# A change to a kernel

A Trainium2 kernel in raw Bass. Each change is traced through the code before it is run; then its result is given, and at the end why.

## The inputs

From the reference program:

~~~python
kernel_name = 'mk_perceiver_d1_seqx_r4_1b7396'
~~~

The reference program's inputs, by name, type and shape:

~~~text
x: float32 [4, 256, 256]
ctx_1024: float32 [4, 4096, 256]
mask_BxS2_bk0: bool [4, 4096]
L0_xattn_g1: float32 [256]
L0_xattn_b1: float32 [256]
L0_xattn_g2: float32 [256]
L0_xattn_b2: float32 [256]
L0_xattn_Wq: float32 [256, 1024]
L0_xattn_Wkv: float32 [256, 2048]
L0_xattn_Wout: float32 [1024, 256]
L0_attn_Qw: float32 [256, 256]
L0_attn_Kw: float32 [256, 256]
L0_attn_Vw: float32 [256, 256]
L0_ffn_wqkv: float32 [2, 256, 1536]
L0_ffn_q_scale: float32 [2, 64]
L0_ffn_k_scale: float32 [2, 64]
L0_ffn_wo: float32 [2, 512, 256]
L0_ffn_ln_g: float32 [2, 256]
L0_ffn_ln_b: float32 [2, 256]
L0_ffn_w1: float32 [2, 256, 1364]
L0_ffn_b1: float32 [2, 1364]
L0_ffn_w2: float32 [2, 682, 256]
L0_ffn_b2: float32 [2, 256]
~~~

## The kernel

This version passes the check below. Parts that the changes do not touch are left out, as marked.

~~~python
import math
from contextlib import ExitStack
import numpy as np
import concourse.bass as bass
from concourse import mybir
F32 = mybir.dt.float32
F32R = mybir.dt.float32r
I32 = mybir.dt.int32
U8 = mybir.dt.uint8
ALU = mybir.AluOpType
ACT = mybir.ActivationFunctionType
X_AXIS = mybir.AxisListType.X
P = 128
# ... lines 14 to 16 left out
B, L, D = 4, 256, 256
CTX = 4096
H, DH = 16, 64
CH = 128
NCH = CTX // CH
KB = 2 * CH
PAIRS = NCH // 2
KC = D // P
# ... lines 25 to 27 left out
GU = 2 * QT
TILES = B * QT
ITEMS = 1 + NCH
LAST_AT = NCH
SLOT_AT = NCH + 1
COUNT_AT = SLOT_AT + PAIRS + 1
PLAN = COUNT_AT + 2
FINISH_BUFFER = (0, 1, 1, 0)
LH, LDH, LI = 8, 64, 512
HID = 682
HB = 6
DEPTH = 2
def split_product(pe, out, stationary, moving, first, last):
    (s_hi, s_lo), (m_hi, m_lo) = stationary, moving
    pe.matmul(out, s_hi, m_hi, start=first, stop=False)
    pe.matmul(out, s_hi, m_lo, start=False, stop=False)
    return pe.matmul(out, s_lo, m_hi, start=False, stop=last)
KINDS = {"latents": 2, "pair": 2, "half": 1}
def cross_stage(nc, t, sems, args):
    names = (
        "raw_loaded", "pen_loaded", "pen_ready", "q_done", "q_hi", "q_ready", "state_zero",
        "stats_done", "var", "std", "rstd_done", "z_ready", "z_turned", "wide", "x_hi", "x_ready",
        "k_done", "k_hi", "k_ready", "v_done", "v_ready",
# ... lines 51 to 59 stand in the diff
    wk = [w[:, :, 0:H * DH] for w in t.wkv]
    wv = [w[:, :, H * DH:2 * H * DH] for w in t.wkv]
    def counts(eng, b):
# ... lines 63 to 73 stand in the diff
            with eng.Fori(0, count) as i:
                body(eng.snap(loads + b + 1 + i), b, "pair", "pair", i, loads + i + 2)
            m = eng.snap(loads + b + 1 + count)
            body(m, b, "half", "pair", count, None, final)
            return eng.snap(m + 1), loads + count + 2
        body(0, 0, "latents", None, 0, 1)
        if before:
            before()
        eng.wait_ge(s["plan_done"], 1)
        with eng.Fori(0, B - 1) as b:
            m, loads = rest(b, False)
            body(m, b + 1, "latents", "half", 0, loads)
        m, _ = rest(B - 1, True)
        body(m, B, None, "half", 0, None)
# ... lines 88 to 94 stand in the diff
        if j < 0:
            return None if prev is None else (m - 1, j + NG, KINDS[prev])
        return None
    with nc.Block() as block:
        @block.sync
        def _(sp):
            rows = args["x"].rearrange("b (t p) d -> p (b t) d", p=P)
            wkv = args["L0_xattn_Wkv"].rearrange("(k p) n -> p k n", p=P)
            sp.dma_start(t.mask_cols[:], args["mask_BxS2_bk0"].rearrange("b (c k) -> (b c) k", k=CH)).then_inc(s["mask_loaded"], 16)
            sp.dma_start(t.x[:, 0:QT, :], rows[:, 0:QT, :]).then_inc(s["first_x_loaded"], 16)
            sp.dma_start(t.ident[:], args["ident"]).then_inc(s["ident_loaded"], 16)
            sp.dma_start(t.wq_raw[:], args["L0_xattn_Wq"].rearrange("(k p) n -> p k n", p=P)).then_inc(s["wq_loaded"], 16)
            sp.dma_start(t.wkv_raw[:, :, key_cols], wkv[:, :, key_cols]).then_inc(s["wk_loaded"], 16)
            sp.dma_start(t.wkv_raw[:, :, value_cols], wkv[:, :, value_cols]).then_inc(s["wv_loaded"], 16)
            sp.dma_start(t.x[:, QT:TILES, :], rows[:, QT:TILES, :]).then_inc(s["x_loaded"], 16)
            sp.dma_start(t.wout_raw[:], args["L0_xattn_Wout"].rearrange("(k p) n -> p k n", p=P)).then_inc(s["wout_loaded"], 16)
            sp.wait_ge(s["plan_rows"], 1)
            sp.dma_start(t.plan_flat[0:1, :].rearrange("p (b c) -> p b c", b=B), t.plan_rows[:]).then_inc(s["plan_moved"], 16)
            sp.wait_ge(s["plan_done"], 1)
            with sp.Fori(0, B) as b:
                count, loads = counts(sp, b)
                def load(m, keys):
                    sp.wait_ge(s["z_ready"], m)
                    for k, key in enumerate(keys):
                        sp.dma_start(t.raw[:, 0, k, :], tokens[bass.ds(key, CH), :]).then_inc(s["raw_loaded"], 16)
# ... lines 120 to 123 left out
                def first_key(at):
# ... lines 125 to 129 left out
        def _(pe):
# ... lines 131 to 159 left out
            def scores(m, g, kts):
                width = kts * P
                if g % 2 == 0:
                    pe.wait_ge(s["k_ready"], 4 * m + g // 2 + 1)
                pe.wait_ge(s["s_read"], 8 * m + g + 1)
                for qt in range(QT):
                    for q, k, first, end in ((t.qh, t.kh, True, False), (t.qh, t.kl, False, False), (t.ql, t.kh, False, True)):
                        for o, rows in enumerate((slice(0, DH), slice(DH, P))):
                            last = pe.matmul(t.s_ps[g % 2][:, QT * o + qt, 0:width], q[rows, g, qt * P:(qt + 1) * P],
                                             k[rows, g, 0:width], start=first, stop=end)
                last.then_inc(s["s_done"], 1)
# ... lines 171 to 199 left out
            def output_projection(b, qt):
                for k in range(8):
                    last = split_product(pe, t.s_ps[1 - qt][:, 0, :], [o[:, k, qt * P:(qt + 1) * P] for o in t.ot],
                                         [w[:, k, :] for w in t.wout], k == 0, k == 7)
                last.then_inc(s["out_done"], 1)
            def projections(m, b, kind, j, final):
                kts = KINDS[kind]
                if j == 0:
# ... lines 208 to 218 stand in the diff
                    project_values(1, 1)
                elif j == 3:
                    pe.wait_ge(s["v_ready"], 4 * m + 2)
                    project_values(2, 3 - kts)
                elif j == 4:
                    if not final:
# ... lines 225 to 238 left out
                elif j == 7 and not final:
                    pe.wait_ge(s["k_ready"], 4 * m + 5)
                    project_keys(1, KB)
                    if kind == "half":
                        pe.wait_ge(s["q_ready"], 4 * b + 5)
                        query(b + 1, 1, False)
            def body(m, b, kind, prev, i, loads, final=False):
                finish = kind is None or (kind == "latents" and prev == "half")
                for j in range(NG if kind else 7):
                    if kind:
                        if kind == "latents" and j % 2 == 0:
                            pe.wait_ge(s["q_ready"], 4 * b + j // 2 + 1)
                        if finish and j in (2, 3, 5, 6):
                            pe.wait_ge(s["ot_lo"], 4 * b - 4 + {2: 1, 3: 2, 5: 3, 6: 4}[j])
                        if finish and j == 7:
# ... lines 254 to 260 stand in the diff
                    if finish and j in (1, 2, 4, 5):
                        u = {1: 0, 2: 1, 4: 2, 5: 3}[j]
                        if u % 2 == 0:
                            pe.wait_ge(s["o_norm"], 2 * b - 2 + u // 2 + 1)
                        if kind:
                            pe.wait_ge(s["s_read"], 8 * m + j + 2)
# ... lines 267 to 269 left out
                    if finish and j == 6:
# ... lines 271 to 281 left out
                    now = at_step(m, kind, prev, j - 3)
                    if now:
                        weighted_values(*now)
                    if kind and j == 3 and not final:
                        pe.wait_ge(s["v_ready"], 4 * m + (3 if KINDS[kind] == 2 else 4))
                        turn_tokens(m + 1)
                if kind == "half" and not final:
                    pe.wait_ge(s["k_ready"], 4 * m + 6)
                    query(b + 1, 2, False)
# ... lines 291 to 312 stand in the diff
            def query_hi(b, u, first):
                act.wait_ge(s["q_done"], 4 * b + u + 1)
                act.activation(t.qh[:, 2 * u:2 * u + 2, :].rearrange("p m n -> p (m n)"), query_bank(u, first)[:], ACT.Copy
                               ).then_inc(s["q_hi"], 1)
            def deviations(m):
                act.wait_ge(s["var"], m + 1)
# ... lines 319 to 342 left out
            def store_turned(m, g, kts):
# ... lines 344 to 347 left out
                act.activation(t.pt[g % 2][:, 0:count, 0:kts, :], t.turn[0][:].rearrange("p (u k q) -> p u k q", u=count, k=kts),
                               ACT.Copy).then_inc(s["pt_ready"], 3 - kts)
            def store_values(m, u, told):
                act.wait_ge(s["v_done"], 4 * m + u + told)
                act.activation(value_part(u), t.proj[:].rearrange("p (h d) -> p h d", h=NG), ACT.Copy).then_inc(s["v_ready"], told)
            def store_output(b, u):
                act.wait_ge(s["o_turned"], 4 * b - 4 + u + 1)
                act.activation(t.ot[0][:, 2 * u:2 * u + 2, :].rearrange("p k n -> p (k n)"),
                               t.s_ps[FINISH_BUFFER[u]][:, 0:2, :].rearrange("p u n -> p (u n)"), ACT.Copy).then_inc(s["ot_hi"], 1)
            def body(m, b, kind, prev, i, loads, final=False):
                finish = kind is None or (kind == "latents" and prev == "half")
                for j in range(NG if kind else 6):
# ... lines 360 to 364 left out
                    if kind:
# ... lines 366 to 385 left out
                        elif j == 6 and not final:
                            keys_hi(m + 1, 0, KB)
                            if kind == "half":
                                query_hi(b + 1, 0, False)
                        elif j == 7 and not final:
                            keys_hi(m + 1, 1, KB)
                            if kind == "half":
                                query_hi(b + 1, 1, False)
# ... lines 394 to 400 stand in the diff
            def first_deviations(tiles, value):
                act.wait_ge(s["latents_step"], 5 * value - 3)
# ... lines 403 to 431 stand in the diff
            walk(act, body)
        @block.gpsimd
        def _(pool):
            def body(m, b, kind, prev, i, loads, final=False):
                for g in range(NG if kind else 0):
                    cols = slice(GU * g, GU * (g + 1))
                    if prev is None and g == 0:
                        pool.wait_ge(s["state_zero"], 1)
                    if prev == "half" and g % 4 == 0:
                        pool.wait_ge(s["o_norm"], 2 * b - 2 + g // 4 + 1)
                    pool.wait_ge(s["alpha_ready"], 8 * m + g + 1)
                    if prev is not None:
# ... lines 444 to 460 stand in the diff
            dve.memset(t.v[:, :, :, DH:DH + 1], 1.0).then_inc(s["x_added"], 2)
            dve.memset(t.mask8[:, 1, :], 0)
            dve.memset(t.pen[:], 0.0).then_inc(s["pen_ready"], 1)
            dve.memset(t.mstate[:], -BIG).then_inc(s["state_set"], 1)
            dve.memset(t.eps[:], EPS)
            def slot_of(buffer, slot):
# ... lines 467 to 472 stand in the diff
                last.then_inc(s["latents_step"], 1)
                dve.wait_ge(s["latents_step"], 5 * value - 4)
                for k in tiles:
                    last = dve.bn_aggr(t.x_mv[:, k, :], t.x_stats[:, k, :])
                last.then_inc(s["latents_step"], 1)
            def latents_normed(tiles, value):
                dve.wait_ge(s["latents_step"], 5 * value - 1)
                for k in tiles:
                    last = dve.tensor_scalar(t.raw[:, 1 + k // QT, k % QT, :], t.x[:, k, :], t.x_mv[:, k, 0:1], t.x_rstd[:, k:k + 1],
                                             ALU.subtract, ALU.mult)
                last.then_inc(s["latents_step"], 1)
# ... lines 484 to 506 left out
            def tokens_lo(m):
                dve.wait_ge(s["x_hi"], m + 1)
                dve.tensor_tensor(t.xt[1][:], t.wide[:], t.xt[0][:].bitcast(F32), ALU.subtract).then_inc(s["x_ready"], 1)
            def keys_lo(m, u, width):
                dve.wait_ge(s["k_hi"], 4 * m + u + 1)
                dve.tensor_tensor(t.kl[:, 2 * u:2 * u + 2, 0:width], t.proj[:].rearrange("p (m n) -> p m n", m=2)[:, :, 0:width],
                                  t.kh[:, 2 * u:2 * u + 2, 0:width].bitcast(F32), ALU.subtract).then_inc(s["k_ready"], 1)
            def query_lo(b, u, first):
                dve.wait_ge(s["q_hi"], 4 * b + u + 1)
                hi, lo = (q[:, 2 * u:2 * u + 2, :].rearrange("p m n -> p (m n)") for q in (t.qh, t.ql))
                dve.tensor_tensor(lo, query_bank(u, first)[:], hi.bitcast(F32), ALU.subtract).then_inc(s["q_ready"], 1)
            def penalties(b, kind, i, loads):
# ... lines 519 to 524 left out
                dve.tensor_scalar(t.pen[:], t.mask8[:, bass.ds(slot, 1), :].rearrange("p o n -> p (o n)"), -1.0, BIG,
                                  ALU.add, ALU.mult).then_inc(s["pen_ready"], 1)
            def maxima(m, g, kts):
                cols, width = slice(GU * g, GU * (g + 1)), kts * P
# ... lines 529 to 542 left out
                dve.tensor_scalar(t.mbias[:, cols], t.mnew[:, cols], -0.125, None, ALU.mult).then_inc(s["bias_ready"], 1)
                dve.wait_ge(s["bias_ready"], 8 * m + g + 1)
                dve.tensor_copy(t.mstate[:, cols], t.mnew[:, cols])
            def store_turned(m, g, kts):
# ... lines 547 to 551 left out
                dve.tensor_copy(t.pt[g % 2][:, 2:4, :, :].rearrange("p u k q -> p (u k q)"), t.turn[1][:]).then_inc(s["pt_ready"], 1)
            def add_output(m, g, kts):
                cols = slice(GU * g, GU * (g + 1))
                dve.wait_ge(s["pv_done"], 8 * m + g + 1)
                dve.wait_ge(s["rescaled"], 8 * m + g + 1)
                dve.tensor_tensor(t.o[:, cols, :], t.o[:, cols, :], t.pv_ps[:], ALU.add).then_inc(s["o_added"], 1)
            def normalise_output(m, b, half):
                cols = slice(half * H, (half + 1) * H)
                dve.wait_ge(s["o_added"], 8 * m - 4 + 4 * half)
                dve.reciprocal(t.inv[:, cols], t.o[:, cols, DH]).then_inc(s["inverse"], 1)
                dve.wait_ge(s["inverse"], 2 * b - 2 + half + 1)
                dve.tensor_tensor(t.onorm[:, :, half * 512:(half + 1) * 512].rearrange("p q (h d) -> p h q d", h=NG),
                                  t.o[:, cols, 0:DH].rearrange("p (h q) d -> p h q d", q=QT),
                                  t.inv[:, cols].rearrange("p (h q) -> p h q", q=QT).unsqueeze(3).broadcast_to([P, NG, QT, DH]),
                                  ALU.mult).then_inc(s["o_norm"], 1)
            def output_lo(b, u):
                dve.wait_ge(s["ot_hi"], 4 * b - 4 + u + 1)
                out, hi = (o[:, 2 * u:2 * u + 2, :].rearrange("p k n -> p (k n)") for o in (t.ot[1], t.ot[0]))
                dve.tensor_tensor(out, t.s_ps[FINISH_BUFFER[u]][:, 0:2, :].rearrange("p u n -> p (u n)"), hi.bitcast(F32),
                                  ALU.subtract).then_inc(s["ot_lo"], 1)
            def add_result(b, qt):
                dve.wait_ge(s["out_done"], 2 * b - 2 + qt + 1)
                x = t.x[:, bass.ds(b * QT - QT + qt, 1), :].rearrange("p o n -> p (o n)")
                dve.tensor_tensor(x, x, t.s_ps[1 - qt][:, 0, :], ALU.add).then_inc(s["x_added"], 1)
            def body(m, b, kind, prev, i, loads, final=False):
                finish = kind is None or (kind == "latents" and prev == "half")
# ... lines 578 to 583 left out
                for j in range(NG if kind else 6):
# ... lines 585 to 623 left out
                        normalised(m + 1, slot)
                    elif j == 5:
                        tokens_lo(m + 1)
                    elif j == 7:
                        penalties(b, kind, i, loads)
                    if prev is None and j == 1:
                        dve.wait_ge(s["x_loaded"], 16)
# ... lines 631 to 674 stand in the diff
                for b in range(1, B):
                    dve.scalar_tensor_tensor(out=flat[:, b, PLAN - 1:PLAN], in0=flat[:, b - 1, PLAN - 1:PLAN], scalar=1.0,
                                             in1=flat[:, b - 1, COUNT_AT:COUNT_AT + 1], op0=ALU.add, op1=ALU.add).then_inc(s["plan_rows"], 1)
# ... lines 678 to 700 stand in the diff
            walk(dve, body)
def split_blocks(w, k, cols):
    return [part[:, k, cols] for part in w]
def load_parameters(sp, nc, t, s, args):
    def load(dst, src):
        t.param_loads += 1
        sp.dma_start(dst, src).then_inc(s["params_loaded"], 16)
    t.param_loads = 0
    load(t.rot_cos[:], args["rot_cos"])
    load(t.rot_sin[:], args["rot_sin"])
# ... lines 711 to 724 left out
def attend_stage(nc, t, sems, ws, args):
# ... lines 726 to 729 left out
    with nc.Block() as block:
        @block.sync
        def _(sp):
            for k, name in enumerate("QKV"):
                sp.dma_start(t.w_raw[k][:], args[f"L0_attn_{name}w"].rearrange("(k p) n -> p k n", p=P)).then_inc(s["w_loaded"], 16)
            sp.dma_start(t.causal[:], args["causal"]).then_inc(s["mask_loaded"], 16)
# ... lines 736 to 795 left out
        def _(act):
            act.wait_ge(s["var"], 1)
            act.activation(t.std[:], t.mv[:, :, 1], ACT.Sqrt, bias=t.eps[:]).then_inc(s["std"], 1)
            for k in range(3):
                act.wait_ge(s["w_loaded"], 48)
                act.activation(t.w[k][0][:], t.w_raw[k][:], ACT.Copy).then_inc(s["w_hi"], 1)
            for a in range(4):
                half, kc = a // 2, a % 2
                act.wait_ge(s["turned"], a + 1)
                act.activation(t.xt[0][:, kc, half * 512:half * 512 + 512], t.bank[a][:], ACT.Copy).then_inc(s["xt_hi"], 1)
# ... lines 806 to 822 left out
        def _(dve):
            step = [0]
            def then(ins):
                step[0] += 1
                ins.then_inc(s["step"], 1)
                dve.wait_ge(s["step"], step[0])
# ... lines 829 to 839 left out
            for k in range(3):
                dve.wait_ge(s["w_hi"], k + 1)
                dve.tensor_tensor(t.w[k][1][:], t.w_raw[k][:], t.w[k][0][:].bitcast(F32), ALU.subtract).then_inc(s["w_ready"], 1)
            for a in range(4):
                half, kc = a // 2, a % 2
                dve.wait_ge(s["xt_hi"], a + 1)
                hi, lo = (x[:, kc, half * 512:half * 512 + 512] for x in t.xt)
                dve.tensor_tensor(lo, t.bank[a][:], hi.bitcast(F32), ALU.subtract).then_inc(s["xt_ready"], 1)
            for c in range(8):
                half, which, mt = c // 4, c % 4 // 2, c % 2
                dve.wait_ge(s["qk_hi"], c + 1)
                hi, lo = (x[:, mt, half * 512:half * 512 + 512] for x in (t.qt, t.kt)[which])
                dve.tensor_tensor(lo, t.bank[(4 + c) % 8][:], hi.bitcast(F32), ALU.subtract).then_inc(s["qk_ready"], 1)
# ... lines 853 to 856 left out
            dve.wait_ge(s["mask_loaded"], 16)
# ... lines 858 to 882 left out
def weight_pieces(t, args, l):
# ... lines 884 to 886 left out
    pieces = [(f"wqkv{w}", [([part[:, :, w * LI:(w + 1) * LI] for part in t.wqkv + t.wqkv_raw], wqkv[:, :, w * LI:(w + 1) * LI])]) for w in range(3)]
    pieces.append(("wo", [([part[:] for part in t.wo + t.wo_raw], args["L0_ffn_wo"][l].rearrange("(k p) n -> p k n", p=P))]))
    for c in range(3):
        cols = slice(c * 256, min((c + 1) * 256, HID))
# ... lines 891 to 898 left out
def load_piece(sp, s, piece):
    name, blocks = piece
    for (hi, lo, raw), weight in blocks:
        sp.dma_start(raw, weight).then_inc(s[f"{name}_loaded"], 16)
def split_piece(pool, s, piece, l):
    name, blocks = piece
    at = SPLIT_ORDER.index((name, l))
    pool.wait_ge(s[f"{name}_loaded"], 16 * PIECE_LOADS[name] * (l + 1))
    for (hi, lo, raw), weight in blocks:
# ... lines 908 to 910 left out
    for (hi, lo, raw), weight in blocks:
# ... lines 912 to 917 left out
def transformer_stage(nc, t, sems, ws, args, out):
# ... lines 919 to 931 left out
    def w_ready(eng, name, u):
        eng.wait_ge(s["w_split"], 2 * SPLIT_ORDER.index((name, u // B)) + 2)
    keys_of = ((0, slice(0, P), slice(0, P)), (1, slice(P, 3 * P), slice(0, L)))
    second = dict(weight_pieces(t, args, 1))
    with nc.Block() as block:
# ... lines 937 to 981 left out
        def _(pool):
# ... lines 983 to 993 left out
            def hidden_lo(u, k):
                pool.wait_ge(s["u_hi"], count(6, u, k))
                pool.tensor_tensor(t.u[1][:, k, :], t.hidden[k % 2][:], t.u[0][:, k, :].bitcast(F32), ALU.subtract).then_inc(s["u_ready"], 1)
# ... lines 997 to 1035 left out
        def _(pe):
# ... lines 1037 to 1056 left out
            def scores(u, p):
                at = PAIRS_OF * u + p
                if p == 0:
                    pe.wait_ge(s["c_ready"], count(4, u, 3))
                if at:
                    pe.wait_ge(s["s_read"], at)
                qh, ql, kh, kl = t.heads[u % 2]
                for q, cols, keys in keys_of:
                    for a, k, first, end in ((qh, kh, True, False), (qh, kl, False, False), (ql, kh, False, True)):
                        for o, rows in enumerate((slice(0, LDH), slice(LDH, P))):
                            last = pe.matmul(t.s[o][:, cols], a[rows, p, q * P:(q + 1) * P], k[rows, p, keys], start=first, stop=end)
                last.then_inc(s["s_done"], 1)
# ... lines 1069 to 1112 left out
            def edge(u, bank):
                pe.wait_ge(s["edge_row"], u + 1)
                pe.matmul(bank[:, 0:1], t.ones[:], t.edge[:], start=True, stop=True).then_inc(s["edge_done"], 1)
# ... lines 1116 to 1293 left out
        def _(act):
# ... lines 1295 to 1313 left out
            def store_tile(u, i, w, bank):
# ... lines 1315 to 1319 left out
                else:
                    if u >= 2:
                        act.wait_ge(s["pv_done"], count(4, u - 2, 3))
                    act.activation(t.v[:, (2 * u + i) % 4, :, 0:LDH], bank[:].rearrange("p (h d) -> p h d", h=LH), ACT.Copy).then_inc(s["qkv_copied"], 1)
# ... lines 1324 to 1354 left out
            def store_turned(u, p):
# ... lines 1356 to 1359 left out
                act.activation(t.pt[0][:].rearrange("p k q -> p (k q)"), t.turn[0][:, 0:3 * P], ACT.Copy).then_inc(s["pt_act"], 1)
            def output_hi(u, q, bank):
# ... lines 1362 to 1364 left out
                act.activation(t.ot[0][:].rearrange("p k n -> p (k n)"), bank[:], ACT.Copy).then_inc(s["ot_hi"], 1)
# ... lines 1366 to 1371 left out
            def wide_hi(u):
# ... lines 1373 to 1375 left out
                act.activation(t.xm[0][:], t.wide[:], ACT.Copy).then_inc(s["xm_hi"], 1)
# ... lines 1377 to 1382 left out
            def hidden_hi(u, k):
# ... lines 1384 to 1386 left out
                act.activation(t.u[0][:, k, :], t.hidden[k % 2][:], ACT.Copy).then_inc(s["u_hi"], 1)
# ... lines 1388 to 1471 left out
        def _(dve):
            def low_part(lo, full, hi):
                return dve.tensor_tensor(lo, full, hi.bitcast(F32), ALU.subtract)
            def latents_lo(u, bank):
                dve.wait_ge(s["x_hi"], u + 1)
                low_part(t.xt[1][:].rearrange("p (k n) -> p k n", k=KC)[:, :, 0:L], bank[:].rearrange("p (k n) -> p k n", k=KC),
                         t.xt[0][:].rearrange("p (k n) -> p k n", k=KC)[:, :, 0:L]).then_inc(s["x_ready"], 1)
# ... lines 1479 to 1498 left out
            def rotate_sum(u, i):
                dve.wait_ge(s["products"], count(2, u, i))
                dve.tensor_tensor(t.rot[i][:], t.rot[i][:], t.sin_part[:], ALU.add).then_inc(s["summed"], 1)
            def scale_keys(u, i):
# ... lines 1503 to 1506 left out
                dve.tensor_tensor(k_view, k_view, t.k_inv[:].unsqueeze(2).broadcast_to([P, LH, LDH]), ALU.mult).then_inc(s["rotated"], 1)
            def heads_lo(u, i, w, bank):
                dve.wait_ge(s["c_hi"], count(4, u, 2 * i + w))
                hi, lo = (t.heads[u % 2][2 * w + part][:, :, i * P:(i + 1) * P] for part in range(2))
                low_part(lo, bank[:].rearrange("p (k n) -> p k n", k=4), hi).then_inc(s["c_ready"], 1)
# ... lines 1512 to 1530 left out
            def store_turned(u, p):
# ... lines 1532 to 1535 left out
                dve.tensor_copy(t.pt[1][:].rearrange("p k q -> p (k q)"), t.turn[1][:, 0:3 * P]).then_inc(s["pt_dve"], 1)
            def normalise(u, p):
# ... lines 1538 to 1543 left out
                dve.tensor_tensor(t.o[:].rearrange("p q (h d) -> p q h d", h=LH)[:, :, 2 * p:2 * p + 2, :], t.pv[:, :, :, 0:LDH],
                                  t.inv[:].unsqueeze(3).broadcast_to([P, QT, 2, LDH]), ALU.mult).then_inc(s["o_ready"], 1)
            def output_lo(u, q, bank):
                dve.wait_ge(s["ot_hi"], count(2, u, q))
                lo, hi = (o[:].rearrange("p k n -> p (k n)") for o in (t.ot[1], t.ot[0]))
                low_part(lo, bank[:], hi).then_inc(s["ot_lo"], 1)
            def add_output(u, q, bank):
                tile = 2 * (u % B) + q
                dve.wait_ge(s["e_done"], count(2, u, q))
                dve.tensor_tensor(t.y[:, tile, :], t.y[:, tile, :], bank[:, 0:D], ALU.add).then_inc(s["e_added"], 1)
# ... lines 1554 to 1568 left out
            def spread(u):
# ... lines 1570 to 1602 left out
            def wide_lo(u):
                dve.wait_ge(s["xm_hi"], u + 1)
                low_part(t.xm[1][:], t.wide[:], t.xm[0][:]).then_inc(s["xm_ready"], 1)
            def gate(u, k, bank):
# ... lines 1607 to 1609 left out
                dve.scalar_tensor_tensor(out=t.hidden[k % 2][:], in0=bank[:, 0:L], scalar=t.b1[:, u // B, 0, k:k + 1],
                                         in1=t.gelu[k % 2][:], op0=ALU.add, op1=ALU.mult).then_inc(s["gated"], 1)
            def add_down(u, q, bank):
# ... lines 1613 to 1616 left out
                dve.tensor_tensor(t.y[:, tile, :], t.y[:, tile, :], bank[:, 0:D], ALU.add).then_inc(s["y_ready"], 1)
# ... lines 1618 to 1724 left out
def latent_stages(nc, t, sem_maker, args, out):
    with ExitStack() as outer:
        def keep(name, shape, dt=F32):
            return outer.enter_context(nc.sbuf_tensor(f"f_{name}", shape, dt))
        def kept_parts(name, shape):
            hi = keep(f"{name}_hi", shape, F32R)
            with nc.sbuf_tensor(f"f_{name}_raw", shape, F32) as raw:
# ... lines 1732 to 1740 left out
        with ExitStack() as ctx:
            def sb(name, shape, dt=F32):
                return ctx.enter_context(nc.sbuf_tensor(f"a_{name}", shape, dt))
            def parts(name, shape):
                return [sb(f"{name}_{part}", shape, F32R) for part in ("hi", "lo")]
# ... lines 1746 to 1754 left out
            attend_stage(nc, t, sem_maker(ctx, "att"), ws, args)
        with ExitStack() as ctx:
            def sb(name, shape, dt=F32):
                return ctx.enter_context(nc.sbuf_tensor(f"f_{name}", shape, dt))
            def parts(name, shape):
                return [sb(f"{name}_{part}", shape, F32R) for part in ("hi", "lo")]
# ... lines 1761 to 1784 left out
            t.ones, t.edge = sb("ones", [1, P]), sb("edge", [1, 1])
            t.zero, t.log8, t.tick_dve = sb("zero", [P, 1]), sb("log8", [P, 1]), sb("tick_dve", [P, 2])
            t.s, t.turn = ([ctx.enter_context(nc.psum_tensor(f"f_{n}{k}", [P, 512], F32)) for k in range(2)] for n in ("s", "turn"))
            t.pv = ctx.enter_context(nc.psum_tensor("f_pv", [P, QT, 2, LDH + 1], F32))
            t.g = [ctx.enter_context(nc.psum_tensor(f"f_g{k}", [P, 512], F32)) for k in range(3)]
            transformer_stage(nc, t, sem_maker(ctx, "ffn"), ws, args, out)
def program(nc, args, out):
    with ExitStack() as whole:
# ... lines 1793 to 1795 left out
        def sem_maker(ctx, prefix):
            return lambda name: ctx.enter_context(nc.semaphore(f"{prefix}_{name}"))
# ... lines 1798 to 1800 left out
        with ExitStack() as ctx:
            def sb(name, shape, dt=F32):
                return ctx.enter_context(nc.sbuf_tensor(name, shape, dt))
            def parts(name, shape):
                return [sb(f"{name}_{part}", shape, F32R) for part in ("hi", "lo")]
            def split(name, shape):
                hi = sb(f"{name}_hi", shape, F32R)
                with nc.sbuf_tensor(f"{name}_raw", shape, F32) as raw:
                    pass
                return [hi, sb(f"{name}_lo", shape, F32R)], raw
            (t.wkv, t.wkv_raw), (t.wq, t.wq_raw) = split("wkv", [P, KC, 2 * H * DH]), split("wq", [P, KC, H * DH])
            t.wout, t.wout_raw = split("wout", [P, 8, D])
# ... lines 1813 to 1824 stand in the diff
            t.pen = sb("pen", [P, KB])
            t.tick = sb("tick", [P, 3])
            t.stats, t.mv, t.std, t.rstd = sb("stats", [P, 2, 6]), sb("mv", [P, 2, 2]), sb("std", [P, 2]), sb("rstd", [P, 2])
            t.qh, t.ql = (sb(n, [P, NG, L], F32R) for n in ("qh", "ql"))
            t.kh, t.kl = (sb(n, [P, NG, KB], F32R) for n in ("kh", "kl"))
            t.v = sb("v", [P, KT, H, DH + 1])
# ... lines 1831 to 1833 left out
            t.mstate, t.mnew, t.mdiff, t.mbias, t.alpha, t.inv = (
                sb(n, [P, H * QT]) for n in ("mstate", "mnew", "mdiff", "mbias", "alpha", "inv"))
            t.o = sb("o", [P, H * QT, DH + 1])
            t.onorm = sb("onorm", [P, QT, H * DH])
            t.ot = parts("ot", [P, 8, L])
            t.s_ps = [ctx.enter_context(nc.psum_tensor(f"s_ps{k}", [P, GU, KB], F32)) for k in range(2)]
            t.turn = [ctx.enter_context(nc.psum_tensor(f"turn{k}", [P, 512], F32)) for k in range(2)]
            t.proj = ctx.enter_context(nc.psum_tensor("proj", [P, 512], F32))
            t.pv_ps = ctx.enter_context(nc.psum_tensor("pv_ps", [P, GU, DH + 1], F32))
            cross_stage(nc, t, sem_maker(ctx, "cross"), args)
# ... lines 1844 to 1851 stand in the diff
    near = np.where((j <= i) & (i <= j + P), 0.0, -FAR).astype(np.float32)
    c["window"] = np.ascontiguousarray(np.concatenate([near[:P, :P], near[P:]], axis=1))
    half = np.arange(0, LDH, 2, dtype=np.float32)
    pos = np.arange(L, dtype=np.float32)
    freq = pos[:, None] * (np.float32(1.0) / np.float32(10000.0) ** (half / np.float32(LDH)))[None]
    base = (half + np.float32(0.4 * LDH)) / np.float32(1.4 * LDH)
    growth = base[None] ** ((pos - L // 2) / np.float32(P // 2))[:, None]
    growth = np.concatenate([growth, growth], axis=1)
    cos, sin = (np.tile(f(freq), (1, 2)) for f in (np.cos, np.sin))
# ... lines 1861 to 1868 left out
def kernel(**inputs):
# ... lines 1870 to 1872 left out
    arrays, args = {}, {}
    for name, value in list(constants().items()) + [(n, inputs[n]) for n in _INS]:
        a = np.ascontiguousarray(value)
        arrays[f"in_{name}"] = a
        args[name] = nc.dram_tensor(f"in_{name}", a.shape, mybir.dt.from_np(a.dtype), kind="ExternalInput").ap()
# ... lines 1878 to 1881 left out
~~~

## The check

Each version is built for the chip and then run in the instruction-level simulator with its race detector on. The run must end, and the outputs must be finite and agree with the reference within bounds. A version can fail by a data race, a semaphore race, a deadlock, NaN or inf, wrong values, a read of memory that it has not written, or a refusal by the build. The simulator fills memory that was never written with NaN and refuses most reads of bytes that still belong to an earlier tile.

## Change 1, to the kernel above

~~~diff
--- before.py
+++ after.py
@@ -51,9 +51,9 @@
         "s_done", "s_read", "bias_ready", "alpha_ready", "p_ready", "t_done", "pt_ready",
         "pv_done", "rescaled", "o_added", "inverse", "state_set",
         "o_norm", "o_turned", "ot_hi", "ot_lo", "out_done", "x_added",
-        "ident_loaded", "first_x_loaded", "x_loaded", "wq_loaded", "wk_loaded", "wv_loaded", "wout_loaded", "norm_loaded",
-        "mask_loaded", "flagged", "flags_moved", "latents_step",
-        "w_hi", "w_lo", "wq_lo", "plan_step", "plan_rows", "plan_moved", "plan_done")
+        "ident_loaded", "spread_loaded", "first_x_loaded", "x_loaded", "wq_loaded", "wk_loaded", "wv_loaded", "wout_loaded", "norm_loaded",
+        "mask_loaded", "flags_ready", "flags_ranked", "keys_spread", "keys_listed", "latents_step",
+        "w_hi", "w_lo", "plan_step", "plan_rows", "plan_moved", "plan_done")
     s = {n: sems(n) for n in names}
     tokens = args["ctx_1024"].rearrange("b n d -> (b n) d")
     mask_row = args["mask_BxS2_bk0"].rearrange("b (o n) -> o (b n)", o=1)
@@ -63,11 +63,17 @@
         n = eng.value_load(t.plan[0:1, bass.ds(b * PLAN + COUNT_AT, 1)], min_val=1, max_val=PAIRS)
         loads = eng.value_load(t.plan[0:1, bass.ds(b * PLAN + COUNT_AT + 1, 1)], min_val=0, max_val=(B - 1) * (PAIRS + 1))
         return n, loads
-    def low_part(eng, w, k_range, cols):
-        (hi, lo), raw = w
-        return eng.tensor_tensor(lo[:, k_range, cols], raw[:, k_range, cols], hi[:, k_range, cols].bitcast(F32), ALU.subtract)
-    every, half_q, key_cols, value_cols = slice(0, KC), H * DH // 2, slice(0, H * DH), slice(H * DH, 2 * H * DH)
-    wq_all, wkv_all, wout_all = (t.wq, t.wq_raw), (t.wkv, t.wkv_raw), (t.wout, t.wout_raw)
+    def weight_piece(n):
+        if n < 4:
+            (hi, lo), raw, at = t.wq, t.wq_raw, (slice(None), slice(0, KC), slice(n * 256, n * 256 + 256))
+        elif n < 8:
+            (hi, lo), raw, at = t.wkv, t.wkv_raw, (slice(None), slice(0, KC), slice(n * 256 - 1024, n * 256 - 768))
+        elif n < 10:
+            (hi, lo), raw, at = t.wkv, t.wkv_raw, (slice(None), slice(0, KC), slice(n * 512 - 3072, n * 512 - 2560))
+        else:
+            (hi, lo), raw, at = t.wout, t.wout_raw, (slice(None), slice(n * 2 - 20, n * 2 - 18), slice(0, D))
+        return hi[at], lo[at], raw[at]
+    key_cols, value_cols = slice(0, H * DH), slice(H * DH, 2 * H * DH)
     def walk(eng, body, before=None):
         def rest(b, final):
             count, loads = counts(eng, b)
@@ -88,7 +94,9 @@
     def value_part(u):
         return t.v[:, u % 2, (u // 2) * NG:(u // 2 + 1) * NG, 0:DH]
     def query_bank(u, first):
-        return (t.proj, t.turn[0], t.turn[1])[u % 3] if first else (t.turn[1], t.turn[1], t.proj, t.turn[1])[u]
+        if first and u >= 2:
+            return t.s_ps[1][:, 2 * u - 4:2 * u - 2, :].rearrange("p u n -> p (u n)")
+        return t.turn[u] if first else (t.turn[1], t.turn[1], t.proj, t.turn[1])[u]
     def at_step(m, kind, prev, j):
         if 0 <= j < NG:
             return None if kind is None else (m, j, KINDS[kind])
@@ -208,11 +216,13 @@
                     pe.wait_ge(s["k_ready"], 4 * m + 2)
                     if kind == "latents":
                         pe.wait_ge(s["q_ready"], 4 * b + 4)
+                    if isinstance(m, int):
+                        pe.wait_ge(s["w_lo"], 8)
                     project_keys(2, kts * P)
                 elif j == 1:
                     pe.wait_ge(s["k_ready"], 4 * m + 3)
                     if isinstance(m, int):
-                        pe.wait_ge(s["w_lo"], 3)
+                        pe.wait_ge(s["w_lo"], 10)
                     project_values(0, 3 - kts)
                 elif j == 2 and kts == 2:
                     pe.wait_ge(s["v_ready"], 4 * m + 1)
@@ -254,7 +264,8 @@
                             pe.wait_ge(s["x_added"], 2 * b + 1)
                         if kind == "pair" and j == 0:
                             pe.wait_ge(s["x_added"], 2 * b + 2)
-                        scores(m, j, KINDS[kind])
+                        for g in [j] if finish else [j, j + 1] if j % 2 == 0 else []:
+                            scores(m, g, KINDS[kind])
                     now = at_step(m, kind, prev, j - 2)
                     if now:
                         turn_probs(*now)
@@ -291,22 +302,25 @@
                     pe.wait_ge(s["q_ready"], 4 * b + 6)
                     query(b + 1, 3, False)
             def output_weights():
-                pe.wait_ge(s["w_lo"], 4)
+                pe.wait_ge(s["w_lo"], 14)
+            pe.wait_ge(s["spread_loaded"], 16)
+            pe.wait_ge(s["flags_ready"], 1)
+            pe.matmul(t.pv_ps[:, 0, 0:1], t.below[:], t.listed[:, NCH:NCH + 1], start=True, stop=True).then_inc(s["flags_ranked"], 1)
+            pe.wait_ge(s["keys_spread"], 1)
+            pe.matmul(t.pv_ps[0:B, 1, 0:NCH + 1], t.row_of[:], t.listed[:], start=True, stop=True).then_inc(s["keys_listed"], 1)
             pe.wait_ge(s["ident_loaded"], 16)
             turn_tokens(0)
             pe.wait_ge(s["x_ready"], 1)
-            pe.wait_ge(s["wq_lo"], 1)
             for u in range(4):
-                if u == 2:
-                    pe.wait_ge(s["w_lo"], 1)
-                if u == 3:
-                    pe.wait_ge(s["q_ready"], 1)
+                pe.wait_ge(s["w_lo"], u + 1)
                 query(0, u, True)
-            pe.wait_ge(s["w_lo"], 2)
-            pe.wait_ge(s["q_ready"], 4)
+            pe.wait_ge(s["w_lo"], 5)
             project_keys(0, KB)
+            pe.wait_ge(s["w_lo"], 6)
             pe.wait_ge(s["k_ready"], 1)
             project_keys(1, KB)
+            pe.wait_ge(s["q_ready"], 4)
+            pe.wait_ge(s["plan_rows"], 1)
             walk(pe, body, output_weights)
         @block.scalar
         def _(act):
@@ -394,7 +408,8 @@
                         softmax_part(m, j, kts)
                         if prev is None and j == 2:
                             first_deviations(slice(QT, TILES), 2)
-                            weight_hi("wout_loaded", wout_all, slice(0, D))
+                            act.wait_ge(s["wout_loaded"], 16)
+                            weights_hi(range(10, 14))
                 if kind == "half" and not final:
                     query_hi(b + 1, 2, False)
                     query_hi(b + 1, 3, False)
@@ -403,29 +418,30 @@
                 act.activation(t.x_std[:, tiles], t.x_mv[:, tiles, 1], ACT.Ln, bias=t.eps[:]).then_inc(s["latents_step"], 1)
                 act.wait_ge(s["latents_step"], 5 * value - 2)
                 act.activation(t.x_rstd[:, tiles], t.x_std[:, tiles], ACT.Exp, scale=-0.5).then_inc(s["latents_step"], 1)
-            def weight_hi(loaded, w, cols):
-                (hi, lo), raw = w
-                act.wait_ge(s[loaded], 16)
-                act.activation(hi[:, :, cols], raw[:, :, cols], ACT.Copy).then_inc(s["w_hi"], 1)
+            def weights_hi(pieces):
+                for n in pieces:
+                    hi, lo, raw = weight_piece(n)
+                    act.activation(hi, raw, ACT.Copy).then_inc(s["w_hi"], 1)
             act.preload_act_table_set("natural_log_exp_and_others")
+            act.dma_start(t.spread[:], args["spread"]).then_inc(s["spread_loaded"], 16)
             act.dma_start(t.iota[:], args["iota"]).then_inc(s["norm_loaded"], 16)
-            act.dma_start(t.first_key[:], args["first_key"]).then_inc(s["norm_loaded"], 16)
             for col, name in enumerate(("g1", "b1", "g2", "b2")):
                 with nc.allow_non_contiguous_dma("a vector of the width onto the partitions"):
                     act.dma_start(t.norm[:, col // 2, (col % 2) * KC:(col % 2 + 1) * KC], args[f"L0_xattn_{name}"].rearrange("(k p) -> p k", p=P)
                                   ).then_inc(s["norm_loaded"], 16)
-            act.wait_ge(s["flagged"], 1)
-            for b in range(B):
-                act.dma_start(t.scratch[b:b + 1, 0:NCH].rearrange("p (c o) -> p c o", o=1), t.flag_cols[b * NCH:(b + 1) * NCH, 0:1]
-                              ).then_inc(s["flags_moved"], 16)
             first_deviations(slice(0, QT), 1)
             deviations(0)
-            weight_hi("wq_loaded", wq_all, slice(0, H * DH))
+            act.wait_ge(s["wq_loaded"], 16)
+            weights_hi(range(0, 4))
             tokens_hi(0)
-            weight_hi("wk_loaded", wkv_all, key_cols)
-            for u in range(3):
-                query_hi(0, u, True)
-            weight_hi("wv_loaded", wkv_all, value_cols)
+            act.wait_ge(s["wk_loaded"], 16)
+            weights_hi(range(4, 6))
+            query_hi(0, 0, True)
+            weights_hi(range(6, 8))
+            query_hi(0, 1, True)
+            query_hi(0, 2, True)
+            act.wait_ge(s["wv_loaded"], 16)
+            weights_hi(range(8, 10))
             query_hi(0, 3, True)
             keys_hi(0, 0, KB)
             keys_hi(0, 1, KB)
@@ -444,17 +460,8 @@
                         pool.wait_ge(s["o_added"], 8 * m + g - 7)
                     pool.tensor_tensor(t.o[:, cols, :], t.o[:, cols, :],
                                        t.alpha[:, cols].unsqueeze(2).broadcast_to([P, GU, DH + 1]), ALU.mult).then_inc(s["rescaled"], 1)
-            def output_low():
-                pool.wait_ge(s["w_hi"], 4)
-                low_part(pool, wout_all, slice(0, 8), slice(0, D)).then_inc(s["w_lo"], 1)
             pool.memset(t.o[:], 0.0).then_inc(s["state_zero"], 1)
-            pool.wait_ge(s["w_hi"], 1)
-            low_part(pool, wq_all, every, slice(half_q, H * DH)).then_inc(s["w_lo"], 1)
-            pool.wait_ge(s["w_hi"], 2)
-            low_part(pool, wkv_all, every, key_cols).then_inc(s["w_lo"], 1)
-            pool.wait_ge(s["w_hi"], 3)
-            low_part(pool, wkv_all, every, value_cols).then_inc(s["w_lo"], 1)
-            walk(pool, body, output_low)
+            walk(pool, body)
         @block.vector
         def _(dve):
             dve.memset(t.tick[:], 0.0).then_inc(s["s_read"], 2)
@@ -467,6 +474,11 @@
                 if isinstance(slot, int):
                     return buffer[:, slot]
                 return buffer[:, bass.ds(slot, 1)].rearrange("p o k n -> p (o k) n")
+            def weights_lo(pieces):
+                for n in pieces:
+                    hi, lo, raw = weight_piece(n)
+                    dve.wait_ge(s["w_hi"], n + 1)
+                    dve.tensor_tensor(lo, raw, hi.bitcast(F32), ALU.subtract).then_inc(s["w_lo"], 1)
             def latent_moments(tiles, value):
                 for k in tiles:
                     last = dve.bn_stats(t.x_stats[:, k, :], t.x[:, k, :])
@@ -631,44 +643,45 @@
                         latent_moments(range(QT, TILES), 2)
                     elif prev is None and j == 4:
                         latents_normed(range(QT, TILES), 2)
+                    elif prev is None and j in (5, 7):
+                        weights_lo(range(10, 12) if j == 5 else range(12, 14))
                 if kind == "half" and not final:
                     query_lo(b + 1, 2, False)
                     query_lo(b + 1, 3, False)
                 if kind is None:
                     for qt in range(QT):
                         add_result(b, qt)
+            def rank_flags():
+                dve.wait_ge(s["flags_ranked"], 1)
+                dve.wait_ge(s["flags_ready"], 1)
+                dve.scalar_tensor_tensor(out=t.place[:], in0=t.listed[:, NCH:NCH + 1], scalar=-1000.0, in1=t.pv_ps[:, 0, 0:1],
+                                         op0=ALU.mult, op1=ALU.add).then_inc(s["plan_step"], 1)
+                dve.wait_ge(s["plan_step"], 1)
+                dve.tensor_scalar(t.listed[:, 0:NCH], t.ranks[:], t.place[:], t.first_key[:], ALU.is_equal, ALU.mult
+                                  ).then_inc(s["keys_spread"], 1)
             def plan():
-                step = [0]
+                step = [1]
                 def then(ins):
                     step[0] += 1
                     ins.then_inc(s["plan_step"], 1)
                     dve.wait_ge(s["plan_step"], step[0])
-                flags, upto, place, twice = (t.scratch[0:B, k * ITEMS:k * ITEMS + NCH] for k in range(4))
-                twice = t.scratch[0:B, 3 * ITEMS:4 * ITEMS]
-                chunks, pairs, odd, dead = upto[:, NCH - 1:NCH], t.few[:, 0:1], t.few[:, 1:2], t.few[:, 2:3]
+                twice, less = t.scratch[0:B, 0:ITEMS], t.scratch[0:B, ITEMS:ITEMS + NCH]
+                chunks, pairs, odd, dead = (t.few[:, k:k + 1] for k in range(4))
                 count = t.plan_rows[:, COUNT_AT:COUNT_AT + 1]
-                then(dve.memset(t.ones[:], 1.0))
-                dve.wait_ge(s["norm_loaded"], 96)
-                dve.wait_ge(s["flags_moved"], 16 * B)
-                then(dve.tensor_tensor_scan(upto, t.ones[0:B, :], flags, 0.0, ALU.mult, ALU.add))
-                then(dve.tensor_scalar(place, flags, -1001.0, 1000.0, ALU.mult, ALU.add))
-                then(dve.tensor_tensor(place, place, upto, ALU.add))
-                hits = t.hits[0:B]
-                then(dve.tensor_tensor(hits, place.unsqueeze(1).broadcast_to([B, NCH, NCH]),
-                                       t.iota[:, 0:NCH].unsqueeze(2).broadcast_to([B, NCH, NCH]), ALU.is_equal))
-                then(dve.tensor_tensor(hits, hits, t.first_key[:].unsqueeze(1).broadcast_to([B, NCH, NCH]), ALU.mult))
-                then(dve.tensor_reduce(t.plan_rows[:, 0:NCH], hits, X_AXIS, ALU.add))
-                then(dve.tensor_tensor(flags, flags, t.first_key[:], ALU.mult))
-                then(dve.tensor_reduce(t.plan_rows[:, LAST_AT:LAST_AT + 1], flags, X_AXIS, ALU.max))
-                then(dve.tensor_scalar(twice, t.iota[:], 2.0, None, ALU.mult))
-                then(dve.tensor_scalar(place, twice[:, 1:1 + NCH], chunks, None, ALU.is_le))
-                then(dve.tensor_reduce(pairs, place, X_AXIS, ALU.add))
+                dve.wait_ge(s["norm_loaded"], 80)
+                dve.memset(t.plan_rows[:, PLAN - 1:PLAN], 0.0)
+                dve.tensor_scalar(twice, t.iota[:], 2.0, None, ALU.mult)
+                dve.wait_ge(s["keys_listed"], 1)
+                dve.tensor_copy(t.plan_rows[:, 0:NCH], t.pv_ps[0:B, 1, 0:NCH])
+                dve.tensor_reduce(t.plan_rows[:, LAST_AT:LAST_AT + 1], t.pv_ps[0:B, 1, 0:NCH], X_AXIS, ALU.max)
+                then(dve.tensor_copy(chunks, t.pv_ps[0:B, 1, NCH:NCH + 1]))
+                then(dve.tensor_scalar(less, twice[:, 1:1 + NCH], chunks, None, ALU.is_le))
+                then(dve.tensor_reduce(pairs, less, X_AXIS, ALU.add))
                 then(dve.tensor_scalar(count, pairs, 1.0, None, ALU.max))
                 then(dve.scalar_tensor_tensor(out=odd, in0=pairs, scalar=-2.0, in1=chunks, op0=ALU.mult, op1=ALU.add))
                 then(dve.tensor_scalar(dead, odd, -1.0, 1.0, ALU.mult, ALU.add))
                 then(dve.tensor_scalar(t.plan_rows[:, SLOT_AT:COUNT_AT], t.iota[:, 0:PAIRS + 1], count, dead, ALU.is_equal, ALU.mult))
-                then(dve.tensor_scalar(t.plan_rows[:, SLOT_AT:SLOT_AT + 1], pairs, 1.0, None, ALU.is_lt))
-                dve.memset(t.plan_rows[:, PLAN - 1:PLAN], 0.0).then_inc(s["plan_rows"], 1)
+                dve.tensor_scalar(t.plan_rows[:, SLOT_AT:SLOT_AT + 1], pairs, 1.0, None, ALU.is_lt).then_inc(s["plan_rows"], 1)
             def plan_sums():
                 dve.wait_ge(s["plan_moved"], 16)
                 flat = t.plan_flat[:].rearrange("p (b c) -> p b c", b=B)
@@ -678,23 +691,30 @@
                     dve.wait_ge(s["plan_rows"], b + 1)
                 dve.tensor_copy(t.plan[:], t.plan_flat[:]).then_inc(s["plan_done"], 1)
             dve.wait_ge(s["mask_loaded"], 16)
-            dve.tensor_reduce(t.flag_cols[:], t.mask_cols[:], X_AXIS, ALU.max).then_inc(s["flagged"], 1)
+            dve.tensor_reduce(t.listed[:, NCH:NCH + 1], t.mask_cols[:], X_AXIS, ALU.max).then_inc(s["flags_ready"], 1)
             dve.wait_ge(s["first_x_loaded"], 16)
             latent_moments(range(0, QT), 1)
+            dve.wait_ge(s["spread_loaded"], 16)
+            rank_flags()
             latents_normed(range(0, QT), 1)
             dve.wait_ge(s["latents_step"], 5)
             statistics(0, 1)
             variances(0)
             normalised(0, 1)
-            dve.wait_ge(s["norm_loaded"], 96)
+            weights_lo(range(0, 2))
+            dve.wait_ge(s["norm_loaded"], 80)
             gained(0, 1)
-            dve.wait_ge(s["w_hi"], 1)
-            low_part(dve, wq_all, every, slice(0, half_q)).then_inc(s["wq_lo"], 1)
+            weights_lo(range(2, 3))
             tokens_lo(0)
+            weights_lo(range(3, 5))
             plan()
-            for u in range(3):
-                query_lo(0, u, True)
+            weights_lo(range(5, 6))
+            query_lo(0, 0, True)
             plan_sums()
+            weights_lo(range(6, 8))
+            query_lo(0, 1, True)
+            query_lo(0, 2, True)
+            weights_lo(range(8, 10))
             query_lo(0, 3, True)
             keys_lo(0, 0, KB)
             keys_lo(0, 1, KB)
@@ -1813,12 +1833,14 @@
             t.norm = sb("norm", [P, 2, 2 * KC])
             t.raw, t.mask8 = sb("raw", [P, 1 + B, KT, D]), sb("mask8", [P, 2, KB], U8)
             t.plan = sb("plan", [1, B * PLAN], I32)
-            t.mask_cols, t.flag_cols = sb("mask_cols", [P, CH], U8), sb("flag_cols", [P, 1])
+            t.mask_cols, t.listed, t.place = sb("mask_cols", [P, CH], U8), sb("listed", [P, NCH + 1]), sb("place", [P, 1])
+            t.spread = sb("spread", [P, P + NCH + B + 1])
+            t.below, t.ranks, t.row_of, t.first_key = (t.spread[:, a:a + n] for a, n in ((0, P), (P, NCH), (P + NCH, B), (P + NCH + B, 1)))
             t.x_stats, t.x_mv = sb("x_stats", [P, TILES, 6]), sb("x_mv", [P, TILES, 2])
             t.x_std, t.x_rstd = sb("x_std", [P, TILES]), sb("x_rstd", [P, TILES])
-            t.iota, t.first_key, t.ones = sb("iota", [B, ITEMS]), sb("first_key", [B, NCH]), sb("ones", [B, NCH])
-            t.scratch, t.few = sb("scratch", [B, 4 * ITEMS]), sb("few", [B, 3])
-            t.hits, t.plan_rows, t.plan_flat = sb("hits", [B, NCH, NCH]), sb("plan_rows", [B, PLAN]), sb("plan_flat", [1, B * PLAN])
+            t.iota = sb("iota", [B, ITEMS])
+            t.scratch, t.few = sb("scratch", [B, 2 * ITEMS]), sb("few", [B, 4])
+            t.plan_rows, t.plan_flat = sb("plan_rows", [B, PLAN]), sb("plan_flat", [1, B * PLAN])
             t.z = sb("z", [P, 2, D])
             t.wide = sb("wide", [P, KC, KB])
             t.xt = parts("xt", [P, KC, KB])
@@ -1844,8 +1866,10 @@
         latent_stages(nc, t, sem_maker, args, out)
 def constants():
     c = {"ident": np.eye(P, dtype=np.float32), "iota": np.tile(np.arange(ITEMS, dtype=np.float32), (B, 1))}
-    c["next_slot"] = np.minimum(np.arange(B) + 2, B).astype(np.float32)[:, None]
-    c["first_key"] = (np.arange(B)[:, None] * CTX + np.arange(NCH)[None] * CH).astype(np.float32)
+    chunk, row = np.arange(B * NCH) % NCH, np.arange(B * NCH) // NCH
+    below = (row[:, None] == row[None]) & (chunk[:, None] <= chunk[None])
+    ranks = np.tile(np.arange(NCH) - 999.0, (B * NCH, 1))
+    c["spread"] = np.concatenate([below, ranks, row[:, None] == np.arange(B), (row * CTX + chunk * CH)[:, None]], axis=1).astype(np.float32)
     i, j = np.arange(L)[:, None], np.arange(L)[None]
     seen = np.where(j <= i, 0.0, -BIG).astype(np.float32)
     c["causal"] = np.ascontiguousarray(seen.reshape(QT, P, L).transpose(1, 0, 2))
~~~

### Trace

1. Hunks in order.
 - Names: `spread_loaded`, `flags_ready`, `flags_ranked`, `keys_spread`, `keys_listed` come in; `flagged`, `flags_moved`, `wq_lo` go.
 - `low_part` becomes `weight_piece(n)`, n = 0..13.
 - `query_bank`: first queries use `turn[0]`, `turn[1]` and the two halves of `s_ps[1]`.
 - PE: `w_lo` waits 8 and 10; scores issued in pairs unless `finish`; prelude gains two matmuls into `pv_ps` and a `plan_rows` wait.
 - ACT: hi parts in pieces, a `spread` DMA, no flag DMAs.
 - Pool: its lo parts removed.
 - DVE: `weights_lo`, `rank_flags`, shorter `plan`, new order.
 - Buffers `listed`, `place`, `spread`; constant `spread`.

2. Piece indices. wq pieces 0..3 cover 0:1024. wkv pieces 4..7 cover 0:1024; piece 8 is 4096-3072=1024 to 1536, and piece 9 is 1536 to 2048. wout pieces 10..13 cover rows 0:2, 2:4, 4:6, 6:8. All columns are covered once.

3. Does lo clobber raw too soon? `split` frees `raw` before allocating lo, so the two appear to share bytes. DVE waits `w_hi` n+1 before `tensor_tensor(lo, raw, hi...)`, and ACT's only read of raw piece n is the instruction that makes that increment. The DVE access is element on element in place. ACT waits each load semaphore before its pieces. That wait chain closes the question.

4. `w_lo` thresholds. DVE alone now increments it, in order 1..14. A query u fills two 128-wide groups, 256 columns, which is piece u, under `w_lo` u+1. Keys u=0 need piece 4 (wait 5), u=1 piece 5 (wait 6), u=2 and later pieces 6 and 7 (wait 8). Values need pieces 8 and 9 (wait 10). Output needs 14, which is 10 plus two at j=5 and two at j=7. ACT produces `w_hi` 11..14 at j=2, before DVE's j=5. Every consumer's number matches.

5. Ranking arithmetic. `B*NCH` = 128, and `spread` is 128+32+4+1 = 165 columns, equal to `P + NCH + B + 1`. The matmul gives out[m] = sum over k of below[k,m]·flag[k], the inclusive rank. For a live chunk of rank 1, place = -1000+1 = -999 and `ranks[0]` = -999, so slot 0 matches; rank 32 gives -968 = 31-999. A dead chunk has place 0..31, and ranks are all negative, so nothing matches. The second matmul sums each batch's rows: columns 0..31 are first keys, column 32 the chunk count. Keys go up to 127·128 = 16256, a seven-bit multiple of 128, and each sum has at most one nonzero term.

6. Operand rules. `scalar_tensor_tensor` takes one PSUM tensor, `pv_ps[:, 0, 0:1]`, beside SBUF `listed`; the Trainium skill allows a VectorE instruction at most one PSUM tensor input. `place` and `first_key` as two pointer scalars are both fp32, so they have the same dtype, as it requires. The matmuls have N = 1 and 33, M = 128 and 4.

7. `pv_ps` hazards. The tile is 4·65·4 = 1040 bytes. The second `start=True` matmul lands in the same bank; per the Trainium skill it clears bits, not data, and the first group is finished. DVE's read precedes `keys_spread`, with a `plan_step` 1 wait between, and PE waits `keys_spread` before writing again. DVE's three later reads follow `keys_listed`. PE's next writes there are `weighted_values` in the walk, and `pe.wait_ge(s["plan_rows"], 1)` precedes the walk. The increment comes after several `then` waits, the first on the last of the three reads. No collision.

8. `plan`. `step = [1]` continues from rank_flags' increment, so the first `then` waits for 2. `norm_loaded` totals iota 16 plus 4·16 = 80, matching both waits. `twice` and the row copies precede the first `then` on the same queue, and consumers come after that wait. `less` counts 2,4,..,64 ≤ chunks, giving chunks//2. Columns 0:32, 32, 33:50, 50 and 51 of `plan_rows` are all written before the increment; the LAST_AT maximum equals the old maximum of live first keys. `scratch` needs 33+32 of its 66 columns. `plan_rows` remains incremented by DVE only.

9. Query banks at start. Could `turn[0]` still be in use when query 0 writes it? `pe.wait_ge(s["x_ready"], 1)` comes after DVE turned the tokens into `wide`; the old code wrote both turn banks behind the same wait. `s_ps[1]` is [P,4,256] fp32, 4096 bytes: u=2 and u=3 take one 2 KiB bank each. The first score into it, g=1, follows `q_ready` 4. `proj` is no longer a first-query bank, so keys 0 may start without `q_ready`, and keys 1 waits `k_ready` 1.

10. Prelude deadlock search. DVE: flags, moments, rank (PE needs only `spread_loaded`, `flags_ready`), normed (ACT `first_deviations`), normalised, `weights_lo(0,2)` (ACT after `deviations(0)`), gained (PE `turn_tokens(0)`), piece 2, `tokens_lo` (ACT `tokens_hi` after pieces 0..3), pieces 3 and 4, `plan`, piece 5, `query_lo` 0. PE's query 0 needs `w_lo` 1, already there. `plan_sums` needs SP's DMA after `plan_rows` 1. ACT's pieces 6,7 precede query_hi 1 and 2, needing `w_lo` 2,3; pieces 8,9 then query 3, needing `w_lo` 4. No cycle.

11. Paired scores. At m=0, j=0, g=1 waits `s_read` 2, met by the initial +2. At j=2, g=3 needs 4, that is items 0 and 1 read. In general an even step j now needs item j-1's scores read by DVE, before PE's step-j `turn_probs(j-2)`. Could DVE's or ACT's step j-1 need PE's step j? The visible pairs match step to step: project_keys(1) at PE j=7 with keys_hi(m+1,1) at ACT j=7. The ACT and DVE `at_step` offsets are left out. At the next m, g=1 waits 8m+2, the previous item 7, whose PE inputs were all issued by step 7.

12. Operands for g=j+1. `k_ready` 4m+g//2+1 and `q_ready` 4b+j//2+1 cover both groups of the pair. Overwriting of qh and kh happens after PE work that follows these scores, so earlier scores only help. `finish` bodies keep single scores, preserving `x_added` 2b+1 at j=7; the following pair's j=0 waits 2b+2, covering both banks' results. Whether the probability buffer's reuse wait is explicit stands in left-out lines.

13. Removed Pool work. Pool's body still waits `state_zero`, `alpha_ready`, `o_added`, and `plan_done` in `walk`. No body line leaned on the removed `w_hi` waits. Replacing the [B,32,32] `hits` (4096 bytes a partition) with `spread` (660) shrinks SBUF.

14. Weighing. Nothing printed produces a fault. The riskiest new access is the plan's use of `pv_ps`, closed by `pe.wait_ge(s["plan_rows"], 1)`; next is the paired `scores`, guarded by `s_read` 8m+g+1, with some residual doubt from unseen ACT and DVE ordering. The forecast is that the version passes.

Verdict before the run: it passes the check (chance of passing: 82 in 100).

### Result

The version passed the check.

## Why change 1 passed

A near version deadlocked:

~~~text
DeadlockException: Deadlock detected!
simulate(): machine quiescent with 25 timeline(s) still parked — deadlock:
  core 0 I-12304: parked on SemWait { wait: SyncWait { sync_type: semaphore, id: 111, ant_name: Some("cross_z_ready"), wait_mode: sem_ge_reg, wait_value: None, wait_reg: Some("SP_tmp_141") }, receive_overhead_ns: 0 }
  core 0 I-288: parked on SemWait { wait: SyncWait { sync_type: semaphore, id: 153, ant_name: Some("cross_keys_read"), wait_mode: sem_ge_imm, wait_value: Some(1), wait_reg: None }, receive_overhead_ns: 12 }
[cut]
~~~

From that version to this one:

~~~diff
--- before.py
+++ after.py
@@ -53,5 +53,5 @@
         "o_norm", "o_turned", "ot_hi", "ot_lo", "out_done", "x_added",
         "ident_loaded", "spread_loaded", "first_x_loaded", "x_loaded", "wq_loaded", "wk_loaded", "wv_loaded", "wout_loaded", "norm_loaded",
-        "mask_loaded", "flags_ready", "flags_ranked", "keys_spread", "keys_listed", "keys_read", "latents_step",
+        "mask_loaded", "flags_ready", "flags_ranked", "keys_spread", "keys_listed", "latents_step",
         "w_hi", "w_lo", "plan_step", "plan_rows", "plan_moved", "plan_done")
     s = {n: sems(n) for n in names}
@@ -321,5 +321,5 @@
             project_keys(1, KB)
             pe.wait_ge(s["q_ready"], 4)
-            pe.wait_ge(s["keys_read"], 1)
+            pe.wait_ge(s["plan_rows"], 1)
             walk(pe, body, output_weights)
         @block.scalar
~~~

The delicate place is `pv_ps`. PE first uses it for `flags_ranked` and `keys_listed`. DVE then reads the second result three times in `plan`, and the walk later reuses the tile.

The line `pe.wait_ge(s["plan_rows"], 1)` stands before `walk(pe, body, output_weights)`. DVE makes that increment on the final `tensor_scalar(...).then_inc(s["plan_rows"], 1)`. That comes after a chain of `then` waits, the first of which is on the third read, `tensor_copy(chunks, ...)`. Later increments come only in `plan_sums`, after `plan_moved`, so the first one meets the wait.

The near version waited on `keys_read` instead. The two versions differ only in the name and in that wait, and no printed line of this version increments `keys_read`. Its message shows a wait on `cross_keys_read` for 1 that never ends. The message does not name the engine, but PE's is the only such wait in the differing lines. The SP wait on `cross_z_ready` is likely a consequence, since tokens cannot advance without PE.

The rule comes from the code and the message: a wait needs an increment that some engine actually reaches. Dropping the wait altogether was not run. By the printed code the three reads would still come before PE's next write of the bank: PE's earlier waits for `w_lo` 6 and `q_ready` 4 are met only by DVE increments that follow `plan`, with its wait on the third read, in DVE's own order.

The trace in hindsight. The forecast was right. Step 7 decided it: it found the three reads of `pv_ps` and closed them with the `plan_rows` wait, which step 14 named again as the closing line. Step 10 found no cycle, and the pass agrees for the simulated run. The recount holds: 165 columns in `spread`, 1040 bytes in `pv_ps`, 52 plan columns, and `w_lo` up to 14.

Steps 4, 7, 9, 10, 11 and 12 rested partly on left-out bodies such as `query`, `project_keys`, `weighted_values` and the softmax offsets. The doubt in steps 11 and 12 about the paired `scores` is settled for the simulator by the pass; nothing there is settled for the chip.

To carry over. When a change borrows a PSUM bank in the prelude and guards its reuse with a semaphore wait, find the printed increment of that very semaphore and check that it comes after the last read of the bank.
